# A change to a kernel

A Trainium2 kernel in raw Bass. Each change is traced through the code before it is run; then its result is given, and at the end why.

## The inputs

The reference program's inputs, by name, type and shape:

~~~text
x: float32 [32, 256, 256]
ctx_1024: float32 [32, 77, 256]
g_xattn: float32 [2]
g_ffn: float32 [2]
L0_xattn_Wq: float32 [256, 256]
L0_xattn_bq: float32 [256]
L0_xattn_Wkv: float32 [512, 256]
L0_xattn_bkv: float32 [512]
L0_xattn_Wo: float32 [256, 256]
L0_xattn_bo: float32 [256]
L0_ffn_w_freq_real: float32 [256, 256]
L0_ffn_w_freq_imag: float32 [256, 256]
L0_ffn_bias: float32 [256]
L1_xattn_wq: float32 [256, 256]
L1_xattn_wk: float32 [256, 256]
L1_xattn_wv: float32 [256, 256]
L1_xattn_wo: float32 [256, 256]
L1_xattn_rel_bias: float32 [32, 16]
L1_ffn_gate_w: float32 [8, 256]
L1_ffn_w_up: float32 [8, 512, 256]
L1_ffn_w_down: float32 [8, 256, 512]
L1_ffn_expert_bias: float32 [8]
~~~

## The kernel

This version passes the check below. Parts that the changes do not touch are left out, as marked.

~~~python
import math
from contextlib import ExitStack, contextmanager
import numpy as np
import concourse.bass as bass
from concourse import mybir
F32, F32R, BF16 = mybir.dt.float32, mybir.dt.float32r, mybir.dt.bfloat16
U32, I32 = mybir.dt.uint32, mybir.dt.int32
ALU, ACT, AX = mybir.AluOpType, mybir.ActivationFunctionType, mybir.AxisListType
P = 128
B, T, D = 32, 256, 256
S = 77
H, DH = 16, 16
G, HG = 2, 8
NC, NK = T // P, D // P
# ... lines 15 to 22 left out
TOK = B * T
PAIRS = B // 2
# ... lines 25 to 28 left out
ROW = D + 1
EPS = 1e-5
LINE = T + S - 1
# ... lines 32 to 39 left out
def constants():
# ... lines 41 to 49 left out
    before = p[:, None] < p[None, :]
    k = np.arange(LINE)
    hot = np.zeros((32, LINE))
    hot[buckets(S - 1 - k), k] = 1
    a = 2 * np.pi * (np.outer(np.arange(D), np.arange(D)) % D) / D
    f = np.float32
    return {
        "c_ident": ident.astype(f), "c_head_of_dim": head_of_dim.astype(f), "c_head_of_rest": head_of_rest.astype(f),
        "c_expand": expand.reshape(H, -1).astype(f), "c_before": before.astype(f), "c_hot": hot.astype(f),
# ... lines 59 to 62 left out
def build(nc, a, out):
# ... lines 64 to 71 left out
    with keep:
        sems = {}
        def sem(name):
            if name not in sems:
                sems[name] = keep.enter_context(nc.semaphore(name))
            return sems[name]
# ... lines 78 to 82 left out
        token_id = sbuf(keep, "token_id", [P, NC])
        gates = sbuf(keep, "gates", [P, 4])
        first_row = sbuf(keep, "first_row", [P, E])
        tile_table = sbuf(keep, "tile_table", [1, 2 * NT], I32)
        sb1 = lambda name, shape, dt=F32: sbuf(part1, name, shape, dt)
        w_hi = sb1("w_hi", [P, 9, NK, D], F32R)
        w_lo = sb1("w_lo", [P, 9, NK, D], F32R)
        wg_hi = sb1("wg_hi", [P, NK, E], F32R)
        wg_lo = sb1("wg_lo", [P, NK, E], F32R)
        wg_raw = sb1("wg_raw", [P, NK, E])
        head_of_dim = sb1("head_of_dim", [P, HG])
        head_of_rest = sb1("head_of_rest", [P, HG])
        expand = sb1("expand", [H, G, KEYS], F32R)
        ident_b = sb1("ident_b", [P, P], BF16)
        ident_r = sb1("ident_r", [P, P], F32R)
        before_b = sb1("before_b", [P, P], BF16)
        ones_b = sb1("ones_b", [P, P], BF16)
        iota_e = sb1("iota_e", [P, E])
        bq = sb1("bq", [P, G])
        bk = sb1("bk", [P, 2, G])
        bv_row = sb1("bv_row", [P, D])
        bo_row = sb1("bo_row", [P, D])
        ffn_row = sb1("ffn_row", [P, D])
        eb_row = sb1("eb_row", [P, E])
        table = sb1("table", [32, H])
        half_power = sb1("half_power", [P, NC])
        bias_hi = sb1("bias_hi", [P, G, NJ + 1, T], F32R)
        bias_lo = sb1("bias_lo", [P, G, NJ + 1, T], F32R)
        bias_t = sb1("bias_t", [P, NC, G, KEYS], BF16)
        x = [sb1(f"x{u}", [P, NC, D]) for u in range(2)]
        xn = [sb1(f"xn{u}", [P, NC, D]) for u in range(2)]
        x_end = sb1("x_end", [P, NC, D])
        xr = sb1("xr", [P, NC, D])
        stats = [sb1(f"stats{u}", [P, NC, 6]) for u in range(2)]
        mv = [sb1(f"mv{u}", [P, NC, 2]) for u in range(2)]
        var = [sb1(f"var{u}", [P, NC]) for u in range(2)]
        rstd = [sb1(f"rstd{u}", [P, NC]) for u in range(2)]
        t_hi = [sb1(f"t_hi{u}", [P, NK, T], F32R) for u in range(2)]
        t_lo = [sb1(f"t_lo{u}", [P, NK, T], F32R) for u in range(2)]
        q_hi = [sb1(f"q_hi{u}", [P, G, T], F32R) for u in range(2)]
        q_lo = [sb1(f"q_lo{u}", [P, G, T], F32R) for u in range(2)]
        ctx = [sb1(f"ctx{u}", [P, NK, S]) for u in range(2)]
        c_hi = sb1("c_hi", [P, NK, 2, 2 * S0 + REST], F32R)
        c_lo = sb1("c_lo", [P, NK, 2, 2 * S0 + REST], F32R)
        SP = S + 1
        k_hi = sb1("k_hi", [P, 2, G, 2, SP], F32R)
        k_lo = sb1("k_lo", [P, 2, G, 2, SP], F32R)
# ... lines 130 to 136 left out
        neg_mx = [sb1(f"neg_mx{u}", [H, T], F32R) for u in range(2)]
        pr = [sb1(f"pr{u}", [P, G, NJ, T]) for u in range(2)]
        pr_rest = [sb1(f"pr_rest{u}", [REST, G, T]) for u in range(2)]
# ... lines 140 to 142 left out
        score = sb1("score", [P, NC, E])
# ... lines 144 to 147 left out
        hot = sb1("hot", [P, 2, NC, E])
        hot_s = sb1("hot_s", [P, 2, NC, E])
        weight = [sb1(f"weight{u}", [P, 2, NC]) for u in range(2)]
# ... lines 151 to 155 left out
        routed = [sb1(f"routed{u}", [P, 2, NC, ROW]) for u in range(2)]
# ... lines 157 to 171 left out
        half_dve = sb1("half_dve", [P, 1])
        fft_in = pr[0][:].rearrange("p g j t -> p (g j t)").rearrange("p (n k d) -> p n k d", n=4, k=NK)
        w_raw = {w: pr[1][:].rearrange("p g j t -> p (g j t)").rearrange("p (n k d) -> p n k d", n=4, k=NK)[:, n]
                 for n, w in enumerate((WQ0, WK0, WO0, WV0))}
        w_raw |= {w: t[:] for w, t in ((WQ1, x[0]), (WK1, x[1]), (WO1, xn[0]), (WV1, xn[1]))}
        WEIGHTS = ((WQ0, "wq0_t"), (WK0, "wk0_t"), (WO0, "wo0_t"), (WV0, "wv0_t"),
                   (WQ1, "L1_xattn_wq"), (WK1, "L1_xattn_wk"), (WO1, "L1_xattn_wo"), (WV1, "L1_xattn_wv"))
        rflat = [r[:].rearrange("p j c d -> p (j c d)") for r in routed]
        fft_neg, fft_ut = (rflat[0][:, n * 512:(n + 1) * 512].rearrange("p (k d) -> p k d", k=NK) for n in range(2))
        fft_vt, wf_full = (rflat[1][:, n * 512:(n + 1) * 512].rearrange("p (k d) -> p k d", k=NK) for n in range(2))
        before_f = x_end[:, 0, 0:P]
        bias_f = pr[0][:].rearrange("p g j t -> p (g j) t")
        bias_rest_f = pr_rest[0][:]
        bias_t_f = pr[1][:].rearrange("p g j t -> p (g j t)").rearrange("p (c g h s) -> p c g h s", c=NC, g=G, h=HG)
        vflat = vb[:].rearrange("p l u n -> p (l u n)")
        expand_raw = vflat[0:H, 0:G * KEYS].rearrange("p (g n) -> p g n", g=G)
        hot_raw = vflat[0:32, 1280:1280 + LINE]
        line_sb = vflat[0:H, 2600:2600 + LINE]
        bias_t_rest_f = vflat[:, 2048:2048 + NC * G * REST].rearrange("p (c g h s) -> p c g h s", c=NC, g=G, h=HG)
# ... lines 191 to 197 stand in the diff
            return bass.AP(t, part0 * row + offset, [[row, parts], *dims])
        sb2 = lambda name, shape, dt=F32: sbuf(part2, name, shape, dt)
        part1.close()
        up_hi = sb2("up_hi", [P, E, NK * HID], F32R)
        up_lo = sb2("up_lo", [P, E, NK * HID], F32R)
        down_hi = sb2("down_hi", [P, E, NH * D], F32R)
        down_lo = sb2("down_lo", [P, E, NH * D], F32R)
        raw = [sb2(f"raw{i}", [P, 1024]) for i in range(4)]
        xe = [sb2(f"xe{i}", [P, ROW]) for i in range(DEEP)]
        ids = [sb2(f"ids{i}", [P, 1], U32) for i in range(DEEP)]
        xt_hi = [sb2(f"xt_hi{i}", [P, NK, P], F32R) for i in range(2)]
        xt_lo = [sb2(f"xt_lo{i}", [P, NK, P], F32R) for i in range(2)]
        relu = [sb2(f"relu{i}", [P, HID]) for i in range(2)]
        h = [sb2(f"h{i}", [P, HID]) for i in range(2)]
        ht_hi = [sb2(f"ht_hi{i}", [P, NH, P], F32R) for i in range(2)]
        ht_lo = [sb2(f"ht_lo{i}", [P, NH, P], F32R) for i in range(2)]
        y = [sb2(f"y{i}", [P, D]) for i in range(DEEP)]
        def passes(hi_a, lo_a, hi_b, lo_b):
# ... lines 216 to 220 left out
        def num(t, per, more):
            return t[0] * per + (t[1] * per + more)
        def wait(engine, name, value):
            if not isinstance(value, int) or value > 0:
                engine.wait_ge(sem(name), value)
        def half(do, a, early, slots):
            def fill(slot):
                for stage, *args in slots.get(slot, ()):
                    do[stage](*args)
# ... lines 230 to 248 left out
            fill(6)
            do["exp"](*a, 1)
            do["by_key"](*a, 2)
            do["exp"](*a, 2)
            fill(7)
            do["sums"](*a, 0, 0)
            do["sums"](*a, 0, 1)
            fill(8)
            do["sums"](*a, 1, 0)
            fill(9)
            do["sums"](*a, 1, 1)
            fill(10)
        def steps(*parts):
            return {n: [step for part in parts for step in part.get(n, ())] for n in range(1, 11)}
        def ffn_steps(u, t):
            return {1: [("turn", "a0", u, t, False)], 2: [("turn_low", "a0", u, t)], 3: [("output", 0, u, t)], 4: [("norm", 1, u, t)],
                    6: [("turn", "t1", u, t, False)], 7: [("turn_low", "t1", u, t), ("ffn", u, t)], 8: [("norm", 2, u, t)],
                    9: [("turn", "t2", u, t, False), ("turn_low", "t2", u, t)]}
        def router_steps(u, t, more):
# ... lines 268 to 283 stand in the diff
                half(do, (0, t, 0), True, steps(before, {4: [("values", 1, t)], 7: [("values_rest", 1, t)]}, spread_steps(0, 1, t), start_steps(1, t), after))
            def second_half(t, before):
                half(do, (1, t, 0), False, steps(before, ffn_steps(0, t), spread_steps(1, 0, t)))
            def third_half(t, more):
                n = (t[0], t[1] + 1)
                half(do, (0, t, 1), False, steps(ffn_steps(1, t), spread_steps(1, 1, t), {
                    5: [("split_ctx", 0, n), ("split_ctx", 1, n)], 7: [("keys", 0, n)]} if more else {}))
            def fourth_half(t, more):
                n = (t[0], t[1] + 1)
                extra = (spread_steps(0, 0, n), {3: [("keys", 1, n)], 4: [("values", 0, n)], 7: [("values_rest", 0, n)]},
                         start_steps(0, n)) if more else ()
                if more:
                    do["keys_taken"](n)
                half(do, (1, t, 1), True, steps(router_steps(0, t, more), *extra, choose_steps(0, t)))
            start = (0, 0)
            do["loads"](start)
            for u in range(2):
                do["load_x"](u, start)
            for u in range(2):
                do["split_ctx"](u, start)
            for l in range(2):
                do["keys"](l, start)
            for n in range(4):
                do["spread"](0, 0, start, n)
            do["values"](0, start)
            do["values_rest"](0, start)
            do["stats0"](0, start)
            do["norm"](0, 0, start)
            do["turn"]("t0", 0, start, False)
            do["turn_low"]("t0", 0, start)
            first_half(start, {}, {})
            second_half(start, {})
            with fori(0, PAIRS - 1) as it:
                t, n = (it, 0), (it, 1)
                do["loads"](n)
                third_half(t, True)
                do["load_x"](0, n)
                do["store_x"](0, t)
                fourth_half(t, True)
                do["load_x"](1, n)
                do["store_x"](1, t)
                first_half(n, steps(send_steps(0, t), router_steps(1, t, False)), choose_steps(1, t))
                second_half(n, send_steps(1, t))
            t = (PAIRS - 1, 0)
            third_half(t, False)
            do["store_x"](0, t)
            fourth_half(t, False)
            do["store_x"](1, t)
# ... lines 332 to 338 stand in the diff
            up(0, 0)
            x_turn(0, 1)
            h_turn(0, 0)
            up(0, 1)
            for j in range(1, DEEP):
                x_turn(0, j + 1)
                down(0, j - 1)
                h_turn(0, j)
                up(0, j + 1)
            with fori(0, NT // DEEP - 2) as k:
                for j in range(DEEP, 2 * DEEP):
                    x_turn(k, j + 1)
                    down(k, j - 1)
                    h_turn(k, j)
                    up(k, j + 1)
            k = NT // DEEP - 2
            for j in range(DEEP, 2 * DEEP):
                if j + 1 < 2 * DEEP:
                    x_turn(k, j + 1)
# ... lines 358 to 364 left out
        def _(sp):
# ... lines 366 to 394 left out
            for e in range(2):
                sp.dma_start(bias_f[e * S0:(e + 1) * S0],
                             bass.AP(line, e * LINE, [[1, S0], [2 * LINE, G * NJ], [1, T]])).then_inc(sem("tab_in"), 16)
            for hh in range(HG):
                sp.dma_start(bias_rest_f[hh * S1:(hh + 1) * S1],
                             bass.AP(line, hh * LINE + S0, [[1, S1], [HG * LINE, G], [1, T]])).then_inc(sem("tab_in"), 16)
# ... lines 401 to 403 left out
                    sp.dma_start(bias_t_f[:, c, g], bass.AP(line, start, [[1, P], [LINE, HG], [1, S0]])).then_inc(sem("tab_in"), 16)
                    sp.dma_start(bias_t_rest_f[:, c, g], bass.AP(line, start + S0, [[1, P], [LINE, HG], [1, S1]])).then_inc(sem("tab_in"), 16)
            sp.wait_ge(sem("zero_ready"), 2)
            sp.dma_start(acc[TOK:TOK + P, :], zero_rows[:, 0:D]).then_inc(sem("acc_zero"), 16)
            sp.wait_ge(sem("setup_vec"), 1)
            sp.wait_ge(sem("setup_act"), 1)
            def loads(t):
                for u in range(2):
                    wait(sp, f"c_hi_ready{u}", num(t, 1, 0))
                    wait(sp, f"c_lo_ready{u}", num(t, 1, 0))
                    sp.dma_start(ctx[u][:], a["ctx_t"][bass.ds(num(t, 2, u), 1), :, :]
                                 .rearrange("b (k p) s -> p (b k) s", p=P)).then_inc(sem(f"ctx_in{u}"), 16)
            def load_x(u, t):
                wait(sp, f"x_added{u}", num(t, 3, 0))
                sp.dma_start(x[u][:], a["x_rows"][bass.ds(num(t, 2 * T, u * T), T), :]
                             .rearrange("(c p) d -> p c d", p=P)).then_inc(sem(f"x_in{u}"), 16)
            def store_x(u, t):
                sp.wait_ge(sem(f"x_added{u}"), num(t, 3, 3))
                sp.dma_start(acc[bass.ds(num(t, 2 * T, u * T), T), :].rearrange("(c p) d -> p c d", p=P), x_end[:])\
                  .then_inc(sem(f"x_out{u}"), 16)
            part1_order({"loads": loads, "load_x": load_x, "store_x": store_x}, sp.Fori)
            sp.wait_ge(sem("ranks_done1"), PAIRS)
            sp.wait_ge(sem("place_ready1"), PAIRS)
            for u in range(2):
                sp.wait_ge(sem(f"routed_ready{u}"), PAIRS)
                sp.wait_ge(sem(f"x_out{u}"), PAIRS * 16)
                sp.wait_ge(sem(f"scattered{u}"), PAIRS * 64)
            sp.wait_ge(sem("table_ready"), 1)
            sp.wait_ge(sem("ended"), 16 * (E + 1))
            for n in range(2 * E):
                if n >= 4:
                    sp.wait_ge(sem("part_hi"), n - 3)
                    sp.wait_ge(sem("part_lo"), n - 3)
                name, k = (("w_up_t", NK), ("w_down_t", NH))[n % 2]
                sp.dma_start(raw[n % 4][:].rearrange("p (k n) -> p k n", k=k),
                             a[name][n // 2].rearrange("(k p) n -> p k n", p=P)).then_inc(sem(f"raw_in{n % 4}"), 16)
            def load(k, j):
                if j >= DEEP:
                    sp.wait_ge(sem("xe_used"), k * DEEP + (j - DEEP + 1))
                    sp.wait_ge(sem("ids_ready"), k * DEEP + (j - DEEP + 1))
                carrier(sp)
                row = sp.value_load(tile_table[0:1, bass.ds(k * DEEP + j, 1)], min_val=0, max_val=IDLE)
                sp.dma_start(xe[j % DEEP][:], sorted_rows[bass.ds(row, P), :]).then_inc(sem(f"xe_in{j % DEEP}"), 16)
            for j in range(DEEP):
                load(0, j)
            with sp.Fori(0, NT // DEEP - 1) as k:
                for j in range(DEEP):
                    load(k, DEEP + j)
        @block.gpsimd
        def _(pool):
            pool.memset(half_power[:], -0.5).then_inc(sem("consts"), 1)
            pool.memset(bk[:, 1, :], 0.0).then_inc(sem("consts"), 1)
            pool.memset(ones_b[:], 1.0).then_inc(sem("consts"), 1)
            pool.iota(iota_e[:], pattern=[[1, E]], base=0, channel_multiplier=0,
                      allow_small_or_imprecise_dtypes=True).then_inc(sem("consts"), 1)
            pool.iota(first_row[:], pattern=[[CAP, E]], base=0, channel_multiplier=0,
                      allow_small_or_imprecise_dtypes=True).then_inc(sem("consts"), 1)
            pool.iota(run[:], pattern=[[CAP, E]], base=0, channel_multiplier=0,
                      allow_small_or_imprecise_dtypes=True).then_inc(sem("consts"), 1)
            pool.iota(token_id[:], pattern=[[P, NC]], base=0, channel_multiplier=1,
                      allow_small_or_imprecise_dtypes=True).then_inc(sem("consts"), 1)
            pool.iota(tile_table[:, 0:NT], pattern=[[1, NT]], base=0, channel_multiplier=0).then_inc(sem("consts"), 1)
            pool.iota(own_row[:], pattern=[[0, 1]], base=0, channel_multiplier=1,
                      allow_small_or_imprecise_dtypes=True).then_inc(sem("consts"), 1)
            pool.memset(zero_rows[:, 0:D], 0.0).then_inc(sem("zero_ready"), 1)
            pool.iota(zero_rows[:, D:ROW], pattern=[[0, 1]], base=TOK, channel_multiplier=1,
                      allow_small_or_imprecise_dtypes=True).then_inc(sem("zero_ready"), 1)
            pool.wait_ge(sem("bias_t_ready"), 2)
            pool.wait_ge(sem("small_copied"), 5)
            pool.wait_ge(sem("line_done"), 1)
            pool.memset(vb[:], 0.0).then_inc(sem("vb_zero"), 1)
            pool.wait_ge(sem("vb_zero"), 1)
# ... lines 476 to 486 left out
            def split_ctx(u, t):
# ... lines 488 to 494 left out
                   .then_inc(sem(f"c_lo_ready{u}"), 1)
            def pow_var(s, u, t):
                pool.wait_ge(sem(f"var_ready{u}"), num(t, 4, s + 1))
                pool.tensor_tensor(rstd[u][:], var[u][:], half_power[:], ALU.pow).then_inc(sem(f"rstd_ready{u}"), 1)
            def norm(s, u, t):
                if s < 2:
                    pool.wait_ge(sem(f"xn_ready{u}"), num(t, 4, s + 1))
                    pool.tensor_tensor(x[u][:], x[u][:], (bo_row, ffn_row)[s][:, None, :].to_broadcast([P, NC, D]), ALU.add)\
                        .then_inc(sem(f"x_biased{u}"), 1)
            def spread(l, u, t, n):
                if n == 0:
                    pool.wait_ge(sem(f"k_hi_ready{l}"), num(t, 1, 1))
                    pool.wait_ge(sem(f"k_lo_ready{l}"), num(t, 1, 1))
                    wait(pool, f"sc_done{u}", num(t, 2 * (G + 1), (l - 1) * (G + 1)))
                to, k = ((kb_hi, k_hi), (kb_lo, k_lo))[n % 2]
                g = n // 2
                mask = head_of_dim[:, :, None]
                pool.tensor_tensor(to[:, l, u, g, 0:MAIN].rearrange("p (h s) -> p h s", h=HG),
                                   k[:, l, g, u, None, 0:S0].to_broadcast([P, HG, S0]), mask.to_broadcast([P, HG, S0]), ALU.mult)
# ... lines 514 to 519 stand in the diff
                pool.wait_ge(sem(f"id_ready{u}"), num(t, 1, 1))
                carrier(pool)
                for j in range(2):
                    for c in range(NC):
                        pool.indirect_dma_start(
                            out=sorted_rows, out_offset=bass.IndirectOffsetOnAxis(ap=place[u][:, j, c:c + 1], axis=0),
                            in_=routed[u][:, j, c, :], in_offset=None).then_inc(sem(f"scattered{u}"), 16)
            pool.wait_ge(sem("consts"), 9)
# ... lines 528 to 534 stand in the diff
            for e in range(E + 1):
                pool.indirect_dma_start(out=sorted_rows, out_offset=bass.IndirectOffsetOnAxis(ap=ends[:, e:e + 1], axis=0),
                                        in_=zero_rows[:], in_offset=None).then_inc(sem("ended"), 16)
            pool.wait_ge(sem("acc_zero"), 16)
            for u in range(2):
                pool.wait_ge(sem(f"x_out{u}"), 16 * PAIRS)
            with pool.Fori(0, NT // DEEP) as k:
                for j in range(DEEP):
                    pool.wait_ge(sem("y_ready"), k * DEEP + (j + 1))
                    pool.wait_ge(sem("ids_ready"), k * DEEP + (j + 1))
                    pool.wait_ge(sem("added"), k * (DEEP * 16) + j * 16)
                    carrier(pool)
                    pool.indirect_dma_start(out=acc, out_offset=bass.IndirectOffsetOnAxis(ap=ids[j][:], axis=0),
                                            in_=y[j][:], in_offset=None, compute_op=ALU.add).then_inc(sem("added"), 16)
            pool.wait_ge(sem("added"), NT * 16)
        @block.scalar
        def _(act):
            act.wait_ge(sem("small_in"), SMALL)
            act.activation(gates[:], gates[:], ACT.Tanh).then_inc(sem("gates_ready"), 1)
# ... lines 554 to 572 left out
            def split_ctx(u, t):
                act.wait_ge(sem(f"ctx_in{u}"), num(t, 16, 16))
                if u == 0:
                    wait(act, "v_done1", num(t, 2, 0))
# ... lines 577 to 580 left out
            def keys(l, t):
                act.wait_ge(sem(f"k_done{l}"), num(t, 1, 1))
                for u in range(2):
                    wait(act, f"kb_ready{l}{u}", num(t, 4, 0))
# ... lines 585 to 591 left out
            def queries(u, t, l):
                act.wait_ge(sem(f"q_done{u}"), num(t, 2, l + 1))
                for g in range(G):
                    act.activation(q_hi[u][:, g], bankA[:, g * T:(g + 1) * T], ACT.Identity,
                                   bias=bq[:, g:g + 1] if l == 0 else bk[:, 1, g:g + 1]).then_inc(sem(f"q_hi_ready{u}"), 1)
            def turn_max(u, t, l):
                act.wait_ge(sem(f"mt_done{u}"), num(t, 2, l + 1))
                act.activation(neg_mx[u][:], sc[0:H, 0, 0:T], ACT.Copy, scale=-1.0).then_inc(sem(f"neg_mx_ready{u}"), 1)
            def exp(u, t, l, g):
                scale = DH ** -0.5 if l == 0 else 1.0
                if g == 0:
                    wait(act, f"pvc_done{u}", num(t, 2 * NC, l * NC))
# ... lines 604 to 610 left out
            def choose(u, t):
# ... lines 612 to 614 left out
            def weigh(u, t):
                act.wait_ge(sem(f"weight_ready{u}"), num(t, 1, 1))
                wait(act, f"scattered{u}", num(t, 64, 0))
                for j in range(2):
                    for c in range(NC):
                        last = act.activation(routed[u][:, j, c, 0:D], xr[:, c, :], ACT.Copy, scale=weight[u][:, j, c:c + 1])
                last.then_inc(sem(f"routed_ready{u}"), 1)
            part1_order({"split_ctx": split_ctx, "keys": keys, "turn": turn, "queries": queries, "turn_max": turn_max,
                         "exp": exp, "choose": choose, "weigh": weigh}, act.Fori)
# ... lines 624 to 642 left out
        def _(dve):
            links = [0]
            def link(ins, t=(0, 0)):
                links[0] += 1
                ins.then_inc(sem("dve_link"), 1)
                dve.wait_ge(sem("dve_link"), links[0] if isinstance(t[0], int) else t[0] * LINKS + links[0])
            dve.wait_ge(sem("fft_in"), 64)
            dve.tensor_scalar(fft_neg, fft_in[:, 3], -1.0, None, ALU.mult).then_inc(sem("fft_uv_out"), 1)
# ... lines 651 to 656 left out
            link(dve.tensor_scalar(wf_gate[:], gates[:, 2:3], 1.0 / D, None, ALU.mult))
            link(dve.tensor_scalar(bo_row[:], bo_row[:], gates[:, 0:1], None, ALU.mult))
            link(dve.tensor_scalar(ffn_row[:], ffn_row[:], gates[:, 2:3], None, ALU.mult))
            dve.wait_ge(sem("w_in"), 16 * len(WEIGHTS))
            for n, (w, _name) in enumerate(WEIGHTS):
                dve.wait_ge(sem("w_hi_ready"), n + 1)
                scale = gates[:, WO.index(w):WO.index(w) + 1] if w in WO else 1.0
                last = dve.scalar_tensor_tensor(out=w_lo[:, w], in0=w_raw[w], scalar=scale, in1=w_hi[:, w],
                                                op0=ALU.mult, op1=ALU.subtract)
            last.then_inc(sem("w_split"), 1)
            dve.wait_ge(sem("small_copied"), 5)
            dve.tensor_tensor(wg_lo[:], wg_raw[:], wg_hi[:], ALU.subtract).then_inc(sem("w_split"), 1)
            dve.wait_ge(sem("fft_done"), 1)
            dve.tensor_scalar(wf_full, sc[:, 4, :].rearrange("p (k n) -> p k n", k=NK), wf_gate[:, 0:1], None, ALU.mult)\
                .then_inc(sem("wf_sum"), 1)
            dve.wait_ge(sem("wf_sum"), 1)
            dve.wait_ge(sem("w_hi_ready"), len(WEIGHTS) + 1)
            dve.tensor_tensor(w_lo[:, WF], wf_full, w_hi[:, WF], ALU.subtract).then_inc(sem("w_split"), 1)
            dve.wait_ge(sem("bias_hi_ready"), 2)
            dve.tensor_tensor(bias_lo[:, :, 0:NJ, :], bias_f[:].rearrange("p (g j) t -> p g j t", g=G), bias_hi[:, :, 0:NJ, :], ALU.subtract)
            dve.tensor_tensor(bias_lo[0:REST, :, NJ, :], bias_rest_f, bias_hi[0:REST, :, NJ, :], ALU.subtract).then_inc(sem("bias_lo_ready"), 1)
            dve.wait_ge(sem("bias_t_ready"), 2)
            dve.wait_ge(sem("bias_lo_ready"), 1)
            dve.wait_ge(sem("consts"), 9)
            dve.tensor_copy(half_dve[:], gates[:, 0:1]).then_inc(sem("setup_vec"), 1)
            dve.wait_ge(sem("v_ones"), 16)
            def keys(l, t):
                dve.wait_ge(sem(f"k_hi_ready{l}"), num(t, 1, 1))
                for g in range(G):
                    last = dve.scalar_tensor_tensor(
                        out=k_lo[:, l, g].rearrange("p u s -> p (u s)"), in0=(bankA, bankC)[l][:, g * 2 * SP:(g + 1) * 2 * SP],
                        scalar=bk[:, l, g:g + 1], in1=k_hi[:, l, g].rearrange("p u s -> p (u s)"), op0=ALU.add, op1=ALU.subtract)
                last.then_inc(sem(f"k_lo_ready{l}"), 1)
            def stats_of(s, u, t):
                rows = x_end if s == 3 else x[u]
                if s == 0:
                    dve.wait_ge(sem(f"x_in{u}"), num(t, 16, 16))
                for c in range(NC):
                    last = dve.bn_stats(stats[u][:, c], rows[:, c])
                link(last, t)
                carrier(dve)
                for c in range(NC):
                    last = dve.bn_aggr(mv[u][:, c], stats[u][:, c])
                link(last, t)
                dve.tensor_scalar(var[u][:], mv[u][:, :, 1], EPS, None, ALU.add).then_inc(sem(f"var_ready{u}"), 1)
            def norm(s, u, t):
                dve.wait_ge(sem(f"rstd_ready{u}"), num(t, 4, s + 1))
                if s == 3:
                    wait(dve, f"routed_ready{1 - u}", num(t, 1, u))
                rows, to = (x_end, xr) if s == 3 else (x[u], xn[u])
                for c in range(NC):
                    last = dve.tensor_scalar(to[:, c], rows[:, c], mv[u][:, c, 0:1], rstd[u][:, c:c + 1], ALU.subtract, ALU.mult)
# ... lines 709 to 713 left out
            def add_x(s, u, t):
# ... lines 715 to 717 left out
                else:
                    wait(dve, f"x_out{1 - u}", num(t, 16, 16 * u))
                dve.tensor_tensor((x_end if s == 2 else x[u])[:].rearrange("p c d -> p (c d)"), x[u][:].rearrange("p c d -> p (c d)"),
                                  bankB[:], ALU.add).then_inc(sem(f"x_added{u}"), 1)
                dve.wait_ge(sem(f"x_added{u}"), num(t, 3, s + 1))
                stats_of(s + 1, u, t)
            def values(u, t):
                dve.wait_ge(sem(f"v_done{u}"), num(t, 2, 1))
                for l in range(2):
                    for e in range(2):
# ... lines 728 to 730 left out
                        if l == 0:
                            last = dve.tensor_tensor(dst, src, view(bv_row, e * DH, pat, e * S0, S0), ALU.add)
# ... lines 733 to 735 left out
            def values_rest(u, t):
                dve.wait_ge(sem(f"v_done{u}"), num(t, 2, 2))
                wait(dve, f"v_ready{1 - u}", num(t, 2, 2 * u))
                link(dve.tensor_tensor(v_tmp[:], bankA[0:REST, 0:D], bv_row[0:REST, :], ALU.add), t)
                for g in range(G):
                    mask = head_of_rest[0:REST, :, None].to_broadcast([REST, HG, DH])
                    dve.tensor_tensor(vr[:, 0, u, g, :, 0:DH], v_tmp[:, g * P:(g + 1) * P].rearrange("p (h d) -> p h d", h=HG), mask, ALU.mult)
                    last = dve.tensor_tensor(vr[:, 1, u, g, :, 0:DH], bankA[0:REST, D + g * P:D + (g + 1) * P].rearrange("p (h d) -> p h d", h=HG), mask, ALU.mult)
                last.then_inc(sem(f"v_ready{u}"), 1)
            def queries_low(u, t, l, g):
                dve.wait_ge(sem(f"q_hi_ready{u}"), num(t, 2 * G, l * G + G))
                dve.scalar_tensor_tensor(
                    out=q_lo[u][:, g], in0=bankA[:, g * T:(g + 1) * T], scalar=bq[:, g:g + 1] if l == 0 else bk[:, 1, g:g + 1],
                    in1=q_hi[u][:, g], op0=ALU.add, op1=ALU.subtract).then_inc(sem(f"q_lo_ready{u}"), 1)
            def by_token(u, t, l, n):
                dve.wait_ge(sem(f"m_done{u}"), num(t, 10, l * 5 + n + 1))
                if n < NC * G:
                    b = TOKEN_BANKS[n]
                    c, g = b // G, b % G
                    dve.tensor_reduce(mx[u][:, c, g * HG:(g + 1) * HG], sc[:, b, :].rearrange("p (h s) -> p h s", h=HG),
                                      AX.X, ALU.max).then_inc(sem(f"m_read{u}"), 1)
                else:
                    dve.tensor_reduce(mx_rest[:].rearrange("p c h -> p (c h)"), sc[:, 4, 0:NC * G * REST].rearrange("p (h s) -> p h s", s=S1),
                                      AX.X, ALU.max).then_inc(sem(f"m_read{u}"), 1)
            def join_max(u, t, l):
                dve.wait_ge(sem(f"m_read{u}"), num(t, 10, l * 5 + 5))
                dve.tensor_tensor(mx[u][:], mx[u][:], mx_rest[:], ALU.max).then_inc(sem(f"mx_ready{u}"), 1)
            def sums(u, t, l, c, g):
                if g == 0:
                    return
                o = sc[:, c, 0:H * VW].rearrange("p (h v) -> p h v", v=VW)
                dve.wait_ge(sem(f"pvc_done{u}"), num(t, 2 * NC, l * NC + c + 1))
                link(dve.reciprocal(rden[:, c], o[:, :, DH]), t)
                dve.tensor_tensor(xn[u][:, c].rearrange("p (h d) -> p h d", d=DH), o[:, :, 0:DH],
                                  rden[:, c, :, None].to_broadcast([P, H, DH]), ALU.mult).then_inc(sem(f"attn_ready{u}"), 1)
# ... lines 771 to 776 stand in the diff
                for c in range(NC):
                    last = dve.max(top[:, c], biased[:, c])
                link(last, t)
                carrier(dve)
# ... lines 781 to 787 stand in the diff
                                             top_f[:, :, j:j + 1].to_broadcast([P, NC, E]), ALU.is_equal)
# ... lines 789 to 804 stand in the diff
                link(dve.tensor_tensor(place_e[:], ranks[:, 0:NC * E].rearrange("p (c e) -> p c e", c=NC),
                                       run[:, None, :].to_broadcast([P, NC, E]), ALU.add), t)
                link(dve.tensor_tensor(place_e[:, 1], ranks[:, NC * E:NC * E + E], place_e[:, 1], ALU.add), t)
                for c in range(NC):
                    link(dve.tensor_tensor(run[:], ranks[:, (NC + c) * E:(NC + c + 1) * E], run[:], ALU.add), t)
                for j in range(2):
                    last = dve.tensor_tensor(hot_p[:, j], hot[:, j], place_e[:], ALU.mult)
                link(last, t)
                link(dve.tensor_reduce(place_f[:], hot_p[:], AX.X, ALU.add), t)
                dve.tensor_copy(place[u][:], place_f[:]).then_inc(sem(f"place_ready{u}"), 1)
            @contextmanager
            def loop(start, end):
                before = links[0]
                with dve.Fori(start, end) as it:
                    yield it
                    assert links[0] - before == LINKS, links[0] - before
                links[0] = before + (end - start) * LINKS
            part1_order({
# ... lines 823 to 829 stand in the diff
            after(dve.tensor_scalar(ends_f[:, 0:E], run[:], own_row[:, 0:1], None, ALU.add))
            after(dve.tensor_scalar(ends_f[:, E:E + 1], own_row[:], float(IDLE), None, ALU.add))
            dve.tensor_copy(ends[:], ends_f[:]).then_inc(sem("ends_ready"), 1)
            after(dve.tensor_tensor(count[:], run[:], first_row[:], ALU.subtract))
            after(dve.tensor_scalar(count_i[:], count[:], float(P - 1), None, ALU.add))
            after(dve.tensor_scalar(tiles_i[:], count_i[:], P.bit_length() - 1, None, ALU.arith_shift_right))
            after(dve.tensor_copy(tiles_f[:], tiles_i[:]))
            after(dve.tensor_copy(until[:, 0:1], tiles_f[:, 0:1]))
            for e in range(1, E):
                after(dve.tensor_tensor(until[:, e:e + 1], until[:, e - 1:e], tiles_f[:, e:e + 1], ALU.add))
            after(dve.scalar_tensor_tensor(out=shift[:, 1:E], in0=until[:, 0:E - 1], scalar=float(-P), in1=first_row[:, 1:E],
                                           op0=ALU.mult, op1=ALU.add))
            after(dve.tensor_copy(step_of[:, 0:1], shift[:, 1:2]))
            after(dve.tensor_tensor(step_of[:, 1:E - 1], shift[:, 2:E], shift[:, 1:E - 1], ALU.subtract))
            after(dve.tensor_scalar(rows_f[:], tile_no[:], float(P), None, ALU.mult))
            after(dve.tensor_scalar(expert_f[:], tile_no[:], until[0:1, 0:1], None, ALU.is_ge))
            for e in range(1, E):
                after(dve.tensor_scalar(past[:], tile_no[:], until[0:1, e - 1:e], None, ALU.is_ge))
                after(dve.scalar_tensor_tensor(out=rows_f[:], in0=past[:], scalar=step_of[0:1, e - 1:e], in1=rows_f[:],
                                               op0=ALU.mult, op1=ALU.add))
                if e > 1:
                    after(dve.tensor_tensor(expert_f[:], expert_f[:], past[:], ALU.add))
            after(dve.tensor_scalar(past[:], tile_no[:], until[0:1, E - 1:E], None, ALU.is_lt))
            after(dve.tensor_scalar(rows_f[:], rows_f[:], float(-IDLE), None, ALU.add))
            after(dve.tensor_tensor(rows_f[:], rows_f[:], past[:], ALU.mult))
            after(dve.tensor_scalar(rows_f[:], rows_f[:], float(IDLE), None, ALU.add))
# ... lines 856 to 869 left out
            def up_part(k, j):
                dve.wait_ge(sem("relu_ready"), k * DEEP + (j + 1))
                dve.scalar_tensor_tensor(out=h[j % 2][:], in0=sc[:, 2 + j % 2, :], scalar=0.0, in1=relu[j % 2][:], op0=ALU.max, op1=ALU.mult)\
# ... lines 873 to 879 left out
        def _(pe):
# ... lines 881 to 899 left out
            def keys(l, t):
# ... lines 901 to 903 left out
                if l == 0:
                    wait(pe, "q_lo_ready0", num(t, 2 * G, 0))
# ... lines 906 to 913 left out
            def values(u, t):
                if u == 0:
                    wait(pe, "q_lo_ready1", num(t, 2 * G, 0))
# ... lines 917 to 925 left out
            def turn(name, u, t, more):
# ... lines 927 to 935 left out
                for k in range(NK):
                    for c in range(NC):
                        last = pe.transpose(bankC[:, k * T + c * P:k * T + (c + 1) * P], rows[:, c, k * P:(k + 1) * P], ident[:])
# ... lines 939 to 949 left out
            def output(l, u, t):
                if (u, l) == (0, 0):
                    wait(pe, "place_ready1", num(t, 1, 0))
                if (u, l) == (1, 1):
                    pe.wait_ge(sem("place_ready0"), num(t, 1, 1))
                rows_by(f"a{l}", u, WO[l], t)
            def ffn(u, t):
                rows_by("t1", u, WF, t)
            def queries(u, t, l):
# ... lines 959 to 961 left out
                for g in range(G):
                    part = slice(g * P, (g + 1) * P)
                    last = product(bankA[:, g * T:(g + 1) * T],
                                   [(w[:, WQ[l], k, part], m[:, k]) for k in range(NK) for w, m in passes(w_hi, w_lo, t_hi[u], t_lo[u])])
                last.then_inc(sem(f"q_done{u}"), 1)
            def by_token(u, t, l, n):
# ... lines 968 to 971 left out
                if n in (1, 3):
                    wait(pe, f"attn_ready{1 - u}", num(t, 2 * NC, (l + u) * NC - (n == 1)))
# ... lines 974 to 986 left out
            def by_key(u, t, l, g):
# ... lines 988 to 991 left out
                for gg, j in [(g, j) for j in range(NJ)] if g < G else [(n, NJ) for n in range(G)]:
                    rows = P if j < NJ else REST
                    dst = sc[:, 2 * gg + j // 2, (j % 2) * T:(j % 2 + 1) * T] if j < NJ else sc[0:REST, 4, gg * T:(gg + 1) * T]
# ... lines 995 to 1011 left out
            def gate(u, t):
# ... lines 1013 to 1018 left out
            def places(u, t):
                pe.wait_ge(sem(f"hot_ready{u}"), num(t, 1, 1))
# ... lines 1021 to 1026 left out
            part1_order({
                "keys": keys, "keys_taken": keys_taken, "values": values, "values_rest": values_rest, "turn": turn, "output": output, "ffn": ffn,
                "queries": queries, "by_token": by_token, "turn_max": turn_max, "by_key": by_key, "sums": sums, "gate": gate,
                "places": places,
# ... lines 1031 to 1065 left out
def kernel(**inputs):
# ... lines 1067 to 1071 left out
    arrays["wq0_t"] = arrays.pop("L0_xattn_Wq").T
    arrays["wk0_t"] = kv[:D].T
    arrays["wv0_t"] = kv[D:].T
    arrays["wo0_t"] = arrays.pop("L0_xattn_Wo").T
    arrays["w_gate_t"] = arrays.pop("L1_ffn_gate_w").T
# ... lines 1077 to 1086 left out
    return result[:TOK].reshape(B, T, D)
~~~

## The check

Each version is built for the chip and then run in the instruction-level simulator with its race detector on. The run must end, and the outputs must be finite and agree with the reference within bounds. A version can fail by a data race, a semaphore race, a deadlock, NaN or inf, wrong values, a read of memory that it has not written, or a refusal by the build. The simulator fills memory that was never written with NaN and refuses most reads of bytes that still belong to an earlier tile. The race detector takes semaphore waits and drains, with what follows from them, as order. Queue order serves between TensorE's matmuls and transposes, except in the row-tile case below; on another engine it does not order a compute instruction's write after an earlier compute instruction's read, whatever the distance. It also counts as data races, when nothing orders them, two engines on one PSUM bank and 32-partition quadrant, reads included; two matmuls from different row tiles of one tiling mode into one bank and quadrant; and two Pool instructions in which different Q7 cores both read or both write the same 16 partitions, the cores being counted from each operand's start partition. A wait on an engine's compute instruction covers its earlier compute instructions. Most reads of SBUF or PSUM bytes last written under another tensor's name are refused, padding included.

## Change 1, to the kernel above

~~~diff
--- before.py
+++ after.py
@@ -191,7 +191,7 @@
         bank_ht = (sc[:, 4], bankC[:])
         SMALL = 16 * 16
         TABLES = 16 * (2 + HG + 4 * NC)
-        LINKS = 56
+        LINKS = 52
         TOKEN_BANKS = (2, 0, 3, 1)
         def view(t, offset, dims, part0=0, parts=P):
             row = t[:].ap[0][0]
@@ -268,16 +268,16 @@
             return {1: [("turn", "a1", u, t, False)], 2: [("turn_low", "a1", u, t)], 3: [("output", 1, u, t)], 4: [("norm", 3, u, t)],
                     6: [("turn", "t3", u, t, more)], 7: [("turn_low", "t3", u, t)], 8: [("gate", u, t), ("choose", u, t)]}
         def choose_steps(u, t):
-            return {10: [("weights", u, t)]}
+            return {9: [("columns", u, t)], 10: [("places", u, t), ("weights", u, t)]}
         def send_steps(u, t):
-            return {1: [("places", u, t)], 3: [("weigh", u, t)], 5: [("send", u, t)]}
+            return {3: [("weigh", u, t)], 5: [("send", u, t)]}
         def start_steps(u, t):
             return {5: [("stats0", u, t)], 7: [("norm", 0, u, t)], 8: [("turn", "t0", u, t, False)], 9: [("turn_low", "t0", u, t)]}
         def spread_steps(l, u, t):
             return {4: [("spread", l, u, t, 0)], 6: [("spread", l, u, t, 1)], 8: [("spread", l, u, t, 2), ("spread", l, u, t, 3)]}
         def part1_order(do, fori):
             every = ("queries", "by_token", "join_max", "queries_low", "turn_max", "by_key", "exp", "sums", "turn", "turn_low", "output",
-                     "norm", "ffn", "gate", "choose", "weights", "places", "stats0", "spread", "weigh", "send", "split_ctx", "keys", "values",
+                     "norm", "ffn", "gate", "choose", "columns", "weights", "places", "stats0", "spread", "weigh", "send", "split_ctx", "keys", "values",
                      "values_rest", "keys_taken", "loads", "load_x", "store_x")
             do = {name: do.get(name, lambda *args: None) for name in every}
             def first_half(t, before, after):
@@ -332,7 +332,7 @@
             for slot in steps(send_steps(0, t), router_steps(1, t, False), choose_steps(1, t)).values():
                 for stage, *args in slot:
                     do[stage](*args)
-            for stage in ("places", "weigh", "send"):
+            for stage in ("weigh", "send"):
                 do[stage](1, t)
         def in_order(fori, up, x_turn, down, h_turn):
             x_turn(0, 0)
@@ -514,6 +514,26 @@
                 pool.tensor_tensor(to[:, l, u, g, MAIN:KEYS].rearrange("p (h s) -> p h s", h=HG),
                                    k[:, l, g, u, None, S0:S].to_broadcast([P, HG, S1]), mask.to_broadcast([P, HG, S1]), ALU.mult)\
                     .then_inc(sem(f"kb_ready{l}{u}"), 1)
+            def weights(u, t):
+                pool.wait_ge(sem(f"hot_ready{u}"), num(t, 1, 1))
+                wait(pool, f"routed_ready{u}", num(t, 1, 0))
+                wait(pool, f"scattered{u}", num(t, 64, 0))
+                for j in range(2):
+                    last = pool.tensor_tensor(hot_s[:, j], hot[:, j], score[:], ALU.mult)
+                last.then_inc(sem(f"halved{u}"), 1)
+                step = 1
+                for width in (4, 2):
+                    pool.wait_ge(sem(f"halved{u}"), num(t, 3, step))
+                    pool.tensor_tensor(hot_s[:, :, :, 0:width], hot_s[:, :, :, 0:width], hot_s[:, :, :, width:2 * width], ALU.add)\
+                        .then_inc(sem(f"halved{u}"), 1)
+                    step += 1
+                pool.wait_ge(sem(f"halved{u}"), num(t, 3, 3))
+                pool.tensor_tensor(weight[u][:], hot_s[:, :, :, 0], hot_s[:, :, :, 1], ALU.add).then_inc(sem(f"weight_ready{u}"), 1)
+                for j in range(2):
+                    last = pool.tensor_copy(routed[u][:, j, :, D], token_id[:])
+                last.then_inc(sem(f"id_ready{u}"), 1)
+                pool.wait_ge(sem(f"id_ready{u}"), num(t, 1, 1))
+                pool.tensor_scalar(token_id[:], token_id[:], float(T), None, ALU.add).then_inc(sem("id_next"), 1)
             def send(u, t):
                 pool.wait_ge(sem(f"place_ready{u}"), num(t, 1, 1))
                 pool.wait_ge(sem(f"routed_ready{u}"), num(t, 1, 1))
@@ -528,7 +548,7 @@
             pool.wait_ge(sem("setup_vec"), 1)
             part1_order({
                 "split_ctx": split_ctx, "stats0": lambda u, t: pow_var(0, u, t), "output": lambda l, u, t: pow_var(2 * l + 1, u, t),
-                "ffn": lambda u, t: pow_var(2, u, t), "norm": norm, "spread": spread, "send": send,
+                "ffn": lambda u, t: pow_var(2, u, t), "norm": norm, "spread": spread, "weights": weights, "send": send,
             }, pool.Fori)
             pool.wait_ge(sem("ends_ready"), 1)
             pool.wait_ge(sem("zero_ready"), 2)
@@ -771,6 +791,7 @@
             def choose(u, t):
                 dve.wait_ge(sem(f"es_ready{u}"), num(t, 1, 1))
                 link(dve.tensor_scalar(e1[:], es[u][:], 1.0, None, ALU.add), t)
+                wait(dve, f"weight_ready{1 - u}", num(t, 1, u))
                 link(dve.reciprocal(score[:], e1[:]), t)
                 link(dve.tensor_tensor(biased[:], score[:], eb_row[:, None, :].to_broadcast([P, NC, E]), ALU.add), t)
                 carrier(dve)
@@ -781,7 +802,7 @@
                 for c in range(NC):
                     last = dve.max_index(top_i[:, c], top[:, c], biased[:, c])
                 link(last, t)
-            def weights(u, t):
+            def columns(u, t):
                 link(dve.tensor_copy(top_f[:], top_i[:, :, 0:2]), t)
                 for j in range(2):
                     last = dve.tensor_tensor(hot[:, j], iota_e[:, None, :].to_broadcast([P, NC, E]),
@@ -789,16 +810,6 @@
                 link(last, t)
                 wait(dve, f"ranks_done{1 - u}", num(t, 1, u))
                 dve.tensor_tensor(hot_sum[:], hot[:, 0], hot[:, 1], ALU.add).then_inc(sem(f"hot_ready{u}"), 1)
-                for j in range(2):
-                    last = dve.tensor_tensor(hot_s[:, j], hot[:, j], score[:], ALU.mult)
-                link(last, t)
-                wait(dve, f"routed_ready{u}", num(t, 1, 0))
-                wait(dve, f"scattered{u}", num(t, 64, 0))
-                dve.tensor_reduce(weight[u][:], hot_s[:], AX.X, ALU.add).then_inc(sem(f"weight_ready{u}"), 1)
-                for j in range(2):
-                    last = dve.tensor_copy(routed[u][:, j, :, D], token_id[:])
-                last.then_inc(sem(f"id_ready{u}"), 1)
-                link(dve.tensor_scalar(token_id[:], token_id[:], float(T), None, ALU.add), t)
             def places(u, t):
                 dve.wait_ge(sem(f"ranks_done{u}"), num(t, 1, 1))
                 ranks = bankB
@@ -823,7 +834,7 @@
                 "keys": keys, "stats0": lambda u, t: stats_of(0, u, t), "norm": norm, "turn_low": turn_low,
                 "output": lambda l, u, t: add_x(2 * l, u, t), "ffn": lambda u, t: add_x(1, u, t), "values": values,
                 "values_rest": values_rest, "queries_low": queries_low, "by_token": by_token, "join_max": join_max, "sums": sums,
-                "choose": choose, "weights": weights, "places": places,
+                "choose": choose, "columns": columns, "places": places,
             }, loop)
             after = link
             after(dve.tensor_copy(tile_no[:], tile_table[:, 0:NT]))
~~~

### Trace

**Step 1. The hunks in order.**
- `LINKS` goes from 56 to 52, the per-trip count of `dve_link`.
- `choose_steps` gets `columns` at slot 9, and `places` then `weights` at slot 10. `send_steps` loses `places` from slot 1. `every` gains `columns`.
- The tail loop drops `places` for u=1.
- Pool gains `weights`. It touches `hot`, `score`, `hot_s`, `weight[u]`, `routed[u][..., D]`, `token_id`, and increments semaphores `halved{u}`, `weight_ready{u}`, `id_ready{u}`, `id_next`. Pool's table gains the entry.
- DVE `choose` gains a wait on `weight_ready{1-u}`.
- DVE `weights` becomes `columns`. Its score product, reduce, id copy, token step, and the waits on `routed_ready{u}` and `scattered{u}` go away.

**Step 2. Links.** The removed block holds two links, one on the `hot_s` product and one on the `token_id` step. Each trip calls it for u=0 and u=1, so 4 leave and 56 - 4 = 52. `places` still runs twice a trip: (0,t) in `fourth_half(t)` and (1,t) in `first_half(n)`. The assert is satisfied.

**Step 3. `halved` counts.** The product's j=1 instruction increments to 3t+1. Width 4 waits for 3t+1 and makes 3t+2. Width 2 waits for 3t+2 and makes 3t+3. The final add waits for `num(t, 3, 3)`. For t=0 these are 1, 2, 3; for t=15 they are 46, 47, 48. Only Pool increments. The j=0 product is covered as an earlier instruction.

**Step 4. Widths and operands.** Do widths 4 and 2 fit E? The line defining E is left out. The four part 2 weight tensors hold E rows of `NK * HID` or `NH * D` words, and `dve.max` yields a set of eight that `max_index` matches, which fits E = 8. Folding gives 8 to 4 to 2 to 1, and each add writes exactly its own in0 elements. All operands are fp32 in SBUF and start at partition 0, so each Q7 core stays on its own partitions. The Trainium skill bars Pool from PSUM, which is not touched here. With two hot columns per token, the fold gives the same sum as the reduce, because the others are zeros.

**Step 5. `token_id`.** The step of T waits for `id_ready{u}`, so it follows both copies. Does the next call's copy follow the step, given that `id_next` is never waited on? The next call waits on `halved` increments of Pool instructions issued after that step, and a wait covers earlier instructions. Ordered. The first value comes from Pool's iota, covered by `pool.wait_ge(sem("consts"), 9)`.

**Step 6. `hot` and `score` across engines.** Pool reads after `hot_ready{u}` reaches t+1; the incrementing `hot_sum` add follows `score` and the linked `hot` writes. The next overwrite is in the other unit's `choose`. For u=0 it waits for `weight_ready1` >= t, meaning `weights(1, t-1)` finished; for u=1, `weight_ready0` >= t+1, meaning `weights(0, t)`. Both are issued in earlier halves, so no cycle forms. The new wait stands before the reciprocal into `score`, and `columns` follows it. Closed.

**Step 7. `weight` and `routed`.** Pool's `routed_ready{u}` >= t puts its `weight[u]` write after `weigh(u, t-1)`. Its `scattered{u}` >= 64t puts the id column write after the four scatters of t-1. The early alias of `routed` with the FFT buffers ends before `setup_vec`, which Pool awaits. ACT still waits for `weight_ready` and for `scattered` itself.

**Step 8. bankB with `places` moved up.** PE `places(0,t)` now stands at the end of `fourth_half(t)`; the next bankB product shown is `output(1,1,t)`, which waits for `place_ready0` >= t+1. `places(1,t)` ends `first_half(n)`; then `output(0,0,n)` waits for `place_ready1` >= t+1. Earlier DVE reads of bankB precede the `hot_ready` increment that PE awaits. PE lines 1021 to 1026 are left out. `columns` waits for `ranks_done{1-u}` from a `places` issued earlier, so that wait is met too.

**Step 9. What else leaned on the removed DVE waits?** DVE once ran `wait(dve, f"scattered{u}", num(t, 64, 0))` in `weights`, ahead of `places(u, t)`. `places` ends with `dve.tensor_copy(place[u][:], place_f[:])`. The scatters use `IndirectOffsetOnAxis(ap=place[u][:, j, c:c + 1], axis=0)`, so `place[u]` is an operand of those DMAs and was protected by that wait.

Does anything still order the overwrite? Take u=0, t=1. `send(0,0)` is issued in `first_half`, slot 5, and completes with `scattered0` = 64. `places(0,1)` on DVE waits for `ranks_done0` >= 2, which comes from PE after `hot_ready0`, itself from DVE. `choose(0,1)` waits for `weight_ready1` >= 1; `weights(1,0)` on Pool waited for `scattered1` at 0, that is for nothing. `norm(3,0,1)` waits for `routed_ready1` >= 1; `weigh(1,0)` likewise saw `scattered1` at 0. Pool's new `scattered0` >= 64 stands in `weights(0,1)`, which is after `columns`, and nothing DVE awaits before `places(0,1)` depends on it. ACT's `scattered0` wait is in `weigh(0,1)`, in the following half.

So no completion of `scattered0` reaches DVE before the write.

**Step 10. The same for u=1, and the limits of the finding.** `places(1,1)` needs `scattered1` >= 64. `choose(1,1)` waits for `weight_ready0` >= 2, which brings `scattered0` >= 64 but not `scattered1`. `norm(3,1,1)` waits for `routed_ready0` >= 2, again only `scattered0`. The gap repeats on every trip from t=1.

Later Pool increments reach DVE, for instance `rstd_ready`, but they show that Pool issued the scatters, not that they finished. The Trainium skill's DMA page gives the completion semaphore as the ordering a kernel author has. If the offsets were counted as read by Pool while building descriptors, those increments would cover the read; the skill says Pool generates the descriptors, but not when the offset operand counts as released.

**Step 11. Tail.** `steps` yields slots in order 1 to 10, so `columns`, `places`, `weights` run before the final `weigh` and `send`. SP still awaits `routed_ready`, `scattered` and `ended` before part 2 loads over part 1 memory.

**Step 12. Weighing.** Counts, widths, bank order and the new cross-engine buffers close. The open fault is the DVE write to `place[u]` against the previous pair's scatters that use it as offsets, now without a `scattered{u}` wait on DVE's path. The time between them is long, so values would probably be right, but the race detector looks for order. The forecast is a data race on `place[u]`, with doubt only over when the offset read counts as finished.

Verdict before the run: it fails with a data race (chance of passing: 35 in 100).

### Result

The version failed with a data race.

~~~text
RaceCondition: Single-core race (core 0)
WRITE(place0) without proper synchronization with prior op READ(place0) that updates scattered0 to 16, but this WRITE only waited on scattered0 >= 0.
Prior Instruction I-587 :  PL DMACopy out=[dt.float32@sorted_rows_set:[[257, 66688], [1, 257]]] in=[dt.float32@routed0_set:[[1028, 128], [1, 257]], dt.uint32@place0_set:[[4, 128], [1, 1]], R[Pool_last_index_585]] queue=qPoolDynamic mode=Copy oob_is_err=True cce_op=AluOpType.bypass single_packet=False ant_dge_precooked=False  update:S[scattered0]+=16
Current Instruction I-1762 : DVE TensorCopy wait:S[dve_link]>=R[DVE_tmp_1759] out=[dt.uint32@place0_set:[[4, 128], [1, 4]]] in=[dt.float32@place_f_set:[[4, 128], [1, 4]]]  update:S[place_ready0]++1
~~~

## Trying a fix

Step 9 found this fault: the current TensorCopy in DVE `places` overwrites `place0`, which the prior `DMACopy` reads as offsets before adding 16 to `scattered0`; the write is known only to follow a count of 0. Step 10 gives the same gap for `place1`, so one line using `u` serves both.

~~~diff
--- before.py
+++ after.py
@@ -823,4 +823,5 @@
                 link(last, t)
                 link(dve.tensor_reduce(place_f[:], hot_p[:], AX.X, ALU.add), t)
+                wait(dve, f"scattered{u}", num(t, 64, 0))
                 dve.tensor_copy(place[u][:], place_f[:]).then_inc(sem(f"place_ready{u}"), 1)
             @contextmanager
~~~

Four scatters of 16 make 64 per pair, so the wait puts the copy after every earlier read of `place[u]`. The next `send` waits for `place_ready{u}`, so its increments follow this wait. That earlier `send` stands before this `places` in the order, so no cycle forms. `LINKS` stays 52. The remaining risk is a second fault hidden by the first, in the moved bankB work or Pool's `weights`; steps 3 to 8 make that less likely. Chance of passing: 85 in 100.

The patched version passed the check.

The run confirms the patch in the simulator; the patched version was not run on a chip. The patch cures the fault and adds no more order than needed: it stands directly before the write. It gives up only the overlap of this copy, and of what DVE issues after it, with the previous pair's scatters. A wait in DVE `columns`, ahead of `places`, would also serve. The gap for `place1` was not run alone.

## Why change 1 failed

An engine's compute instruction may overwrite an operand of a DMA, its offsets included, only when the write is ordered after the DMA's use of it, as by a wait that counts that DMA's completion; the wait may be its own, or another engine's whose later increment it awaits. The race detector's message judges the scatter in this way. Before the change, DVE's wait in `weights` gave that order to the later `places`; the change moved it to Pool. On a chip the harm is unclear: Pool's Q7 cores build the descriptors, and the Trainium skill's DMA page makes the completion semaphore the author's ordering.

The trace in hindsight. The forecast of a data race was right, and step 9 decided it. The recount holds: 56 - 4 = 52 links, and `halved` at 46, 47, 48 for t=15. One clause is false: step 4 says that "each add writes exactly its own in0 elements", which holds for the two width adds, but the last add writes `weight[u][:]`; the verdict does not rest on it.

The result settles step 12's doubt for the checker: the offset operand counts as read until the scatter's increment. Step 10's gap for u=1 follows from the code, but no run showed it by itself; the patched version closes it with the same line. E = 8 in step 4 was inferred, and step 8 rested partly on left-out PE lines.

To carry over. When a block with a wait moves to another engine, list every later access that the wait also ordered, on the old engine and on engines that it signals, including writes to the offset operand of an indirect DMA.
